# A change to a kernel

A Trainium2 kernel in raw Bass. Each change is traced through the code before it is run; then its result is given, and at the end why.

## The inputs

The reference program's inputs, by name, type and shape:

~~~text
L0_attn_x: float32 [2, 2048, 256]
L0_attn_qkv_w: float32 [256, 768]
L0_attn_qkv_b: float32 [768]
L0_attn_out_w: float32 [256, 256]
L0_attn_out_b: float32 [256]
L0_ffn_g1: float32 [256]
L0_ffn_be1: float32 [256]
L0_ffn_mix_w: float32 [256, 256]
L0_ffn_mix_b: float32 [256]
L0_ffn_g2: float32 [256]
L0_ffn_be2: float32 [256]
L0_ffn_router_w: float32 [256, 8]
L0_ffn_w1: float32 [8, 256, 1024]
L0_ffn_b1: float32 [8, 1024]
L0_ffn_w2: float32 [8, 1024, 256]
L0_ffn_b2: float32 [8, 256]
~~~

## The kernel

This version passes the check below. Parts that the changes do not touch are left out, as marked.

~~~python
import concourse.bass as bass
from concourse import mybir
from contextlib import ExitStack
F32 = mybir.dt.float32
BF16 = mybir.dt.bfloat16
I32 = mybir.dt.int32
U32 = mybir.dt.uint32
ALU = mybir.AluOpType
ACT = mybir.ActivationFunctionType
AX = mybir.AxisListType
B, S, D = 2, 2048, 256
H, HD = 16, 16
E, F = 8, 1024
P = 128
BH = B * H
T = B * S
NT = T // P
KT = S // P
QC = S // 512
KC = D // P
GT = 4
GROUPS = NT // GT
# ... lines 23 to 30 left out
UNITS = H // QUAD
REGION = T + P
ROW = D + 2
TILES = 71
EARLY = 36
EARLY_GROUPS = GROUPS - 2
SLOT_TILES = 6
class Mem:
    def __init__(self, nc, stack):
        self.nc, self.stack = nc, stack
    def sb(self, name, shape, dtype):
        return self.stack.enter_context(self.nc.sbuf_tensor(name, shape, dtype))
    def ps(self, name, shape, dtype=F32):
        return self.stack.enter_context(self.nc.psum_tensor(name, shape, dtype))
    def sem(self, name):
        return self.stack.enter_context(self.nc.semaphore(name))
class Chain:
    def __init__(self, engine, sem, base=0):
        self.engine, self.sem, self.base, self.n = engine, sem, base, 0
    def then(self, instruction):
        instruction.then_inc(self.sem, 1)
        self.n += 1
        self.engine.wait_ge(self.sem, self.base + self.n)
def constants(nc, dram, keep):
    with ExitStack() as stack:
# ... lines 56 to 61 left out
        loaded = m.sem("co_loaded")
        turned = m.sem("co_turned")
        with nc.Block() as block:
            @block.sync
            def _(sp):
                sp.wait_ge(zeroed, 1)
                sp.dma_start(b_in[0:lines, :], dram["b1"].rearrange("e (c p) -> (e c) p", p=P)
                             ).then_inc(loaded, 16)
            @block.tensor
            def _(pe):
                pe.wait_ge(filled, 4)
                pe.wait_ge(loaded, 16)
                nc.tensor.transpose(p_b[:, :], b_in[:, :], keep["identity"][:, :]).then_inc(turned, 1)
            @block.vector
            def _(dve):
                nc.vector.memset(b_in[:, :], 0.0).then_inc(zeroed, 1)
                dve.wait_ge(turned, 1)
                nc.vector.tensor_copy(keep["b1"][:, :, :].rearrange("p e c -> p (e c)"), p_b[:, 0:lines])
            @block.gpsimd
            def _(pool):
                for tile in (keep["identity"], keep["identity16"]):
                    nc.gpsimd.memset(tile[:, :], 0.0).then_inc(filled, 1)
                pool.wait_ge(filled, 2)
                for tile in (keep["identity"], keep["identity16"]):
                    nc.gpsimd.affine_select(out=tile[:, :], in_=tile[:, :], compare_op=ALU.not_equal, fill=1.0,
                                            base=0, pattern=[[-1, P]], channel_multiplier=1).then_inc(filled, 1)
def project(nc, dram, keep, hi_all, squares, key_sum, select):
    with ExitStack() as stack:
# ... lines 90 to 97 left out
        x_in = m.sb("x_in", [P, 2, GT, D], F32)
# ... lines 99 to 105 left out
        loaded_x = [m.sem(f"pj_loaded_x{i}") for i in range(2)]
# ... lines 107 to 120 left out
        stored = [m.sem(f"pj_stored{i}") for i in range(4)]
        x_rows = dram["x"].rearrange("b s c -> (b s) c")
        identity, v_all = keep["identity"], keep["v_all"]
        with nc.Block() as block:
            def store_parts(sp, b, c):
                for ft in range(4):
# ... lines 127 to 129 left out
                    sp.dma_start(dram["qk"][ft // 2][0, rows, cols], hi_all[:, ft, bass.ds(b * S + c * 512, 512)]
                                 ).then_inc(stored[ft], 16)
                    sp.dma_start(dram["qk"][ft // 2][1:, rows, cols].rearrange("t r n -> r t n"), lower[:, ft, :, :]
                                 ).then_inc(stored[ft], 16)
            @block.sync
            def _(sp):
                sp.dma_start(raw[:, 0:KC, :], dram["qkv_w"].rearrange("(s p) n -> p s n", p=P)).then_inc(loaded_w, 16)
                sp.dma_start(raw[:, KC, :], dram["qkv_b"].partition_broadcast(P)).then_inc(loaded_w, 16)
                sp.dma_start(trig[:, :, :, :].rearrange("p t h j -> p (t h j)"),
                             dram["trig"].partition_broadcast(P)).then_inc(loaded_w, 16)
                sp.sem_inc(x_turned, 4)
                for i in range(4):
                    sp.sem_inc(stored[i], 32)
                def load_x(u, g):
                    sp.dma_start(x_in[:, u, :, :], x_rows[bass.ds(g * 512, 512), :].rearrange("(a p) n -> p a n", p=P)
                                 ).then_inc(loaded_x[u], 16)
                load_x(0, 0)
                with sp.Fori(0, B) as b:
                    for c in range(QC):
                        sp.wait_ge(x_turned, b * (2 * QC) + 2 * c + 4)
                        load_x((c + 1) % 2, b * QC + c + 1 if c < QC - 1 else b * -QC + QC)
                        if c == 0:
                            continue
                        store_parts(sp, b, c - 1)
                    store_parts(sp, b, QC - 1)
                for i in range(4):
                    sp.wait_ge(stored[i], 32 * (GROUPS + 1))
            @block.vector
            def _(dve):
# ... lines 159 to 207 left out
            def _(act):
                act.sem_inc(xT_ready[0], 1)
                act.wait_ge(bias_ready, 1)
                def copy_xT(u, g):
                    act.wait_ge(x_turned, g * 2 + 1 + 4)
                    nc.scalar.activation(xT[:, u, 0, :], p_x[0][:, :], ACT.Identity).then_inc(xT_ready[0], 1)
                copy_xT(0, 0)
                with act.Fori(0, B) as b:
                    for c in range(QC):
                        for ft in range(5):
                            if ft < 4:
# ... lines 219 to 221 left out
                                total = key_sum[:, ft - 2, bass.ds(b * QC + c, 1)] if ft >= 2 else None
                                nc.scalar.activation(hi, p_qk[ft][:, :], ACT.Identity, bias=bias_qk[:, ft:ft + 1],
                                                     accum_out=total).then_inc(hi_ready, 1)
                            if ft > 0:
                                at = b * (4 * QC) + 4 * c + ft - 1
                                act.wait_ge(rest_ready, at + 1 + 4)
                                act.wait_ge(stored[ft - 1], b * (32 * QC) + 32 * c + 32)
# ... lines 229 to 232 left out
            def _(pool):
# ... lines 234 to 256 left out
            def _(pe):
# ... lines 258 to 261 left out
                def turn_x(u, pairs, g):
                    pe.wait_ge(loaded_x[u], pairs * 16 + 16)
# ... lines 264 to 293 left out
def load_head(engine, dram, bh, q_rows, k_rows, loaded):
    for n, (part_q, part_k) in enumerate(zip(Q_ORDER, K_ORDER)):
        rows = slice(n * HD, (n + 1) * HD)
        engine.dma_start(q_rows[rows, :], dram["qk"][0][part_q, bass.ds(bh * HD, HD), :]).then_inc(loaded, 16)
        engine.dma_start(k_rows[rows, :], dram["qk"][1][part_k, bass.ds(bh * HD, HD), :]).then_inc(loaded, 16)
def maxima(nc, dram, keep):
    with ExitStack() as stack:
# ... lines 301 to 310 left out
        loaded = m.sem("mx_loaded")
# ... lines 312 to 317 left out
        stored = m.sem("mx_stored")
        p_turn = p_s[0][:, 0:P // 2].bitcast(BF16)
        with nc.Block() as block:
            @block.sync
            def _(sp):
                wide = sp.value_load(keep["wide"][0:1, 0:1], min_val=0, max_val=P)
                with sp.If(wide > 0):
                    sp.sem_inc(stored, 16)
                    sp.sem_inc(parts_turned, 1)
                    with sp.Fori(0, BH) as bh:
                        sp.wait_ge(parts_turned, bh + 1)
                        load_head(sp, dram, bh, q_rows, k_rows, loaded)
                        sp.wait_ge(row_ready, bh + 1)
                        sp.dma_start(dram["negmax"][bass.ds(bh, 1), :, :].rearrange("o t (a n) -> (o t a) n", n=P),
                                     turned[:, :]).then_inc(stored, 16)
                    sp.wait_ge(stored, 16 * (BH + 1))
            @block.tensor
            def _(pe):
                wide = pe.value_load(keep["wide"][0:1, 0:1], min_val=0, max_val=P)
                with pe.If(wide > 0):
                    with pe.Fori(0, BH) as bh:
                        pe.wait_ge(loaded, (bh + 1) * (16 * 12))
                        for qt in range(KT):
                            if qt >= 2:
                                pe.wait_ge(reduced, bh * KT + qt - 1)
                            for c in range(QC):
                                last = nc.tensor.matmul(p_s[qt % 2][:, c * 512:(c + 1) * 512],
                                                        q_rows[0:ROWS, qt * P:(qt + 1) * P],
                                                        k_rows[0:ROWS, c * 512:(c + 1) * 512], start=True, stop=True)
                            last.then_inc(scored, 1)
                        pe.wait_ge(parts_ready, bh + 1)
                        nc.tensor.transpose(p_turn, columns[:, :],
                                            keep["identity16"][:, :]).then_inc(parts_turned, 1)
                        pe.wait_ge(row_ready, bh + 1)
            @block.vector
            def _(dve):
                wide = dve.value_load(keep["wide"][0:1, 0:1], min_val=0, max_val=P)
                with dve.If(wide > 0):
                    nc.vector.memset(columns[:, :], 0.0)
                    with dve.Fori(0, BH) as bh:
                        steps = Chain(dve, split, bh * 4)
                        for qt in range(KT):
                            dve.wait_ge(scored, bh * KT + qt + 1)
                            nc.vector.tensor_reduce(negmax[:, qt:qt + 1], p_s[qt % 2][:, :], AX.X, ALU.max, negate=True
                                                    ).then_inc(reduced, 1)
                        dve.wait_ge(reduced, bh * KT + KT)
                        dve.wait_ge(parts_turned, bh + 1)
                        steps.then(nc.vector.tensor_copy(parts[:, 0, :], negmax[:, :]))
                        steps.then(nc.vector.tensor_tensor(rest1[:, :], negmax[:, :], parts[:, 0, :], ALU.subtract))
                        steps.then(nc.vector.tensor_copy(parts[:, 1, :], rest1[:, :]))
                        steps.then(nc.vector.tensor_tensor(rest2[:, :], rest1[:, :], parts[:, 1, :], ALU.subtract))
                        nc.vector.tensor_copy(parts[:, 2, :], rest2[:, :]).then_inc(parts_ready, 1)
                        dve.wait_ge(parts_turned, bh + 2)
                        dve.wait_ge(stored, bh * 16 + 16)
                        nc.vector.tensor_copy(turned[:, :], p_turn[0:PARTS * KT, :]).then_inc(row_ready, 1)
def bounds(nc, dram, keep, hi_all, squares, key_sum, select):
    with ExitStack() as stack:
# ... lines 375 to 388 left out
        step = m.sem("bd_step")
# ... lines 390 to 398 left out
        stored = m.sem("bd_stored")
        with nc.Block() as block:
            @block.gpsimd
            def _(pool):
                nc.gpsimd.memset(zeros[:, :].bitcast(U32), 0).then_inc(zeroed, 1)
            @block.sync
            def _(sp):
                load_k(sp, dram, keep, 0, 0)
                sp.wait_ge(zeroed, 1)
                sp.dma_start(dram["negmax"][:, 1:, :].rearrange("h t n -> h (t n)"), zeros[:, :]).then_inc(stored, 16)
                sp.wait_ge(mid_ready, 1)
                for b in range(B):
                    sp.dma_start(dram["negmax"][b * H:(b + 1) * H, 0, :], negmid[32 * b:32 * b + H, :]
                                 ).then_inc(stored, 16)
                sp.wait_ge(stored, 16 * (1 + B))
            @block.tensor
            def _(pe):
                def per_head(dst, b, weights, moving, sem):
                    for c in range(QC):
                        tok = slice(b * S + c * 512, b * S + (c + 1) * 512)
                        for kc in range(KC):
                            last = nc.tensor.matmul(dst[32 * b:32 * b + 32, c * 512:(c + 1) * 512],
                                                    weights(kc, b), moving(kc, tok),
                                                    start=(kc == 0), stop=(kc == KC - 1))
                    last.then_inc(sem, 1)
                for b in range(B):
                    per_head(p_k, b, lambda kc, b: select[:, kc, :], lambda kc, t: squares[:, 2 + kc, t], k_normed)
                for b in range(B):
                    per_head(p_q, b, lambda kc, b: select[:, kc, :], lambda kc, t: squares[:, kc, t], q_normed)
                pe.wait_ge(longest_ready, 1)
                pe.wait_ge(mean_ready, 1)
                for b in range(B):
                    per_head(p_k, b, lambda kc, b: key_mean[:, kc, b, :], lambda kc, t: hi_all[:, kc, t], averaged)
                pe.wait_ge(narrow_ready, 1)
                nc.tensor.matmul(p_q[:, 0:1], ones[:, :], narrow[:, :], start=True, stop=True).then_inc(counted, 1)
            @block.scalar
            def _(act):
                act.wait_ge(longest_ready, 1)
                act.wait_ge(q_normed, B)
                nc.scalar.activation(bound[:, :], p_q[0:R, :], ACT.Sqrt, scale=longest[:, 0:1]
                                     ).then_inc(bound_ready, 1)
            @block.vector
            def _(dve):
# ... lines 442 to 453 left out
                dve.wait_ge(k_normed, B)
                v.tensor_reduce(longest[:, :], p_k[0:R, :], AX.X, ALU.max).then_inc(longest_ready, 1)
                dve.wait_ge(bound_ready, 1)
                dve.wait_ge(averaged, B)
# ... lines 458 to 465 left out
def inverse_root(dve, steps, out, var, w):
    v, half, y = dve, w["half"], out
# ... lines 468 to 470 left out
    for _ in range(2):
# ... lines 472 to 478 left out
ROOT_STEPS = 2 + 2 * 3 + 4
LN_SCALE_STEPS = 1 + 3 + ROOT_STEPS + 1
LN_STEPS = LN_SCALE_STEPS + 1
def norm_stats(dve, inp, w, tiles):
    for a in tiles:
        last = dve.bn_stats(w["stats"][:, a, :], inp[:, a, :])
    return last
# ... lines 486 to 488 left out
def norm_factors(dve, steps, w):
    stats = w["stats"]
    dve.tensor_tensor(w["mean2"], stats[:, :, 1], stats[:, :, 4], ALU.add)
    dve.scalar_tensor_tensor(w["var"], stats[:, :, 2], D * EPS, stats[:, :, 5], ALU.add, ALU.add)
    steps.then(dve.tensor_tensor(w["apart"], stats[:, :, 1], stats[:, :, 4], ALU.subtract))
    steps.then(dve.scalar_tensor_tensor(w["apart"], w["apart"], 0.25, w["apart"], ALU.mult, ALU.mult))
    steps.then(dve.scalar_tensor_tensor(w["var"], w["var"], 1.0 / D, w["apart"], ALU.mult, ALU.add))
    inverse_root(dve, steps, w["rstd"], w["var"], w)
    steps.then(dve.scalar_tensor_tensor(w["shift"], w["mean2"], -0.5, w["rstd"], ALU.mult, ALU.mult))
def layer_norm(dve, steps, out, inp, w):
    norm_scale(dve, steps, inp, w)
    for a in range(GT):
        last = dve.tensor_scalar(out[:, a, :], inp[:, a, :], w["rstd"][:, a:a + 1], w["shift"][:, a:a + 1],
                                 ALU.mult, ALU.add)
    steps.then(last)
def norm_scratch(m, name, tiles=GT):
    w = {"stats": m.sb(name + "_stats", [P, tiles, 6], F32),
         "bits": m.sb(name + "_bits", [P, tiles], I32)}
    for n in ("var", "apart", "mean2", "rstd", "shift", "half", "t"):
        w[n] = m.sb(f"{name}_{n}", [P, tiles], F32)
    return {n: t[tuple(slice(None) for _ in t.shape)] for n, t in w.items()}
# ... lines 510 to 514 left out
def attend_route_experts(nc, dram, keep):
# ... lines 516 to 522 left out
    FIRST = (2, 0, 1)
    JOBS = 10
    OUT_AT = {14: (0, 0), 16: (0, 2), 18: (1, 0), 20: (1, 2)}
    NORM_AT = {48: 0, 52: 1}
# ... lines 527 to 533 stand in the diff
        k_rows = keep["k_rows"]
        probs_at = BH * KT * HD
        q_at = probs_at + RING * PAIR * 512
        probs = keep["w2_place"][:, probs_at:q_at].rearrange("p (r n) -> p r n", r=RING)
# ... lines 538 to 549 left out
        rows = {n: m.sb("rt_" + n, [P, D], F32) for n in ("out_b", "g1", "be1", "mix_b", "g2", "be2")}
        x_in = m.sb("rt_x_in", [P, GT, D], F32)
        x1 = m.sb("rt_x1", [P, GT, D], F32)
        norm1 = m.sb("rt_norm1", [P, GT, D], F32)
        total = m.sb("rt_total", [P, GT, D], F32)
# ... lines 555 to 557 left out
        w = norm_scratch(m, "rt_ln")
# ... lines 559 to 586 left out
        W1_RING = 3
        XR = SLOT_TILES
        room = keep["place"]
        at_quad, at_v, at_probs = 2 * S, 2 * S * UNITS, 2 * S * UNITS + probs_at
# ... lines 591 to 618 left out
        loaded_x = m.sem("rt_loaded_x")
        constants_ready = m.sem("rt_constants_ready")
        carry_ready = m.sem("rt_carry_ready")
        step = m.sem("rt_step")
        x_biased = m.sem("rt_x_biased")
# ... lines 624 to 627 left out
        kept_stored = m.sem("rt_kept_stored")
# ... lines 629 to 633 left out
        placed = m.sem("rt_placed")
        scattered = m.sem("rt_scattered")
        sent = m.sem("rt_sent")
# ... lines 637 to 642 stand in the diff
        loaded_rows = [m.sem(f"ex_loaded_rows{r}") for r in range(XR)]
        loaded_b2 = m.sem("ex_loaded_b2")
        x_turned = m.sem("ex_x_turned")
# ... lines 646 to 651 left out
        added = m.sem("ex_added")
        x_rows = dram["x"].rearrange("b s c -> (b s) c")
        v_all = keep["v_all"]
        identity = keep["identity"]
        STEPS = 3 * LN_STEPS + 19
        LAST = GROUPS - 1
# ... lines 658 to 664 stand in the diff
        def held_before(n):
            earlier = [m for m in range(n) if slot(m) == slot(n)]
            return earlier[-1] if earlier else max(m for m in range(NB) if slot(m) == slot(n)) - NB
# ... lines 668 to 677 left out
        def spread(name):
            return rows[name][:, :].unsqueeze(1).broadcast_to([P, GT, D])
        def first_job(i):
            return (i - 1) * JOBS
        with nc.Block() as block:
            @block.sync
            def _(sp):
# ... lines 685 to 706 left out
                def load_x(i):
                    sp.wait_ge(x_biased, i + 1)
                    sp.dma_start(x_in[:, :, :], x_rows[bass.ds(i * 512, 512), :].rearrange("(a p) n -> p a n", p=P)
                                 ).then_inc(loaded_x, 16)
                def keep_sum(i):
                    sp.wait_ge(kept, i + 2)
                    sp.dma_start(dram["rows_out"][bass.ds(i * 512, 512), :].rearrange("(a p) n -> p a n", p=P),
                                 total[:, :, :]).then_inc(kept_stored, 16)
# ... lines 715 to 746 left out
                def load_rows(i, r):
                    row = sp.value_load(keep["tile_row"][0:1, bass.ds(i, 1)], min_val=0, max_val=E * REGION - P)
                    if not (isinstance(i, int) and i < XR):
                        sp.wait_ge(added, i * 16 - XR * 16 + 16)
                    sp.dma_start(rows_now[:, r, :], dram["rows_in"][bass.ds(row, P), :]).then_inc(loaded_rows[r], 16)
                def load_w1(i, u):
                    e = sp.value_load(keep["tile_expert"][0:1, bass.ds(i, 1)], min_val=0, max_val=E - 1)
                    src = dram["w1"][bass.ds(e, 1), :, :].rearrange("o (s p) n -> p (o s) n", p=P)
                    if not (isinstance(i, int) and i < W1_RING):
                        sp.wait_ge(hidden, i * 2 - W1_RING * 2 + 2)
                    sp.dma_start(w1_now[u][:, :, :], src).then_inc(loaded_w1[u], 16)
# ... lines 758 to 766 left out
                for q in range(UNITS):
                    load_q(1, QC - 1, q, LAST * UNITS + q)
                    repack(LAST * UNITS + q - 2)
                load_x(LAST)
                load_w2(0)
                load_w2(1)
                sp.wait_ge(scored, 2 * NG + LAST * NB + 2 * NG)
                load_w2(2)
                load_w2(3)
                keep_sum(LAST - 1)
                sp.wait_ge(planned, 1)
                sp.wait_ge(v_copied, GROUPS * UNITS)
                load_w1(0, 0)
                load_w1(1, 1)
                sp.wait_ge(scored, 2 * NG + LAST * NB + 3 * NG)
                load_w2(4)
                load_w2(5)
                repack(GROUPS * UNITS - 2)
                sp.wait_ge(sent, EARLY_GROUPS + 1)
                sp.wait_ge(weighed, LAST * NR + 3 * KT + LEAD)
                for r in range(XR):
                    load_rows(r, r)
                sp.wait_ge(scored, 2 * NG + LAST * NB + NB)
                load_w1(2, 2)
                sp.wait_ge(weighed, GROUPS * NR + LEAD)
                sp.dma_start(b2[:, :, :], dram["b2"].partition_broadcast(P)).then_inc(loaded_b2, 16)
                repack(GROUPS * UNITS - 1)
                for r in range(W1_RING, XR):
# ... lines 795 to 817 stand in the diff
                    pool.wait_ge(weighed, unit * KT + KT)
# ... lines 819 to 830 stand in the diff
                                                ).then_inc(total_ready, 1)
                        pool.wait_ge(total_ready, i * 2 + 1)
                        nc.gpsimd.tensor_tensor(total[:, :, :], total[:, :, :], spread("mix_b"), ALU.add
                                                ).then_inc(total_ready, 1)
                        pool.wait_ge(x2_ready, i + 1)
                        nc.gpsimd.tensor_tensor(total[:, :, :], x1[:, :, :], x2[:, :, :], ALU.add
                                                ).then_inc(kept, 1)
                        pool.wait_ge(norm2_ready, i + 1)
                        nc.gpsimd.tensor_tensor(sent_rows[:, 1, :, 0:D], norm1[:, :, :], spread("be2"), ALU.add
# ... lines 840 to 862 left out
                g.iota(pad_home[:, :, :], pattern=[[P, E], [0, 2]], base=2 * T, channel_multiplier=1
# ... lines 864 to 869 left out
                copy_v(0, (0, 0))
                for q in range(1, UNITS):
                    copy_v(q, (0, q))
                copy_v(UNITS, (1 // QC, 0))
                pool.wait_ge(loaded_w, 16 * 9)
                pool.sem_inc(kept, 1)
# ... lines 876 to 891 stand in the diff
                    pool.wait_ge(x_turned, i + 1)
                    nc.gpsimd.tensor_tensor(biased[:, :], b2[:, bass.ds(e, 1), :].rearrange("p o n -> p (o n)"),
                                            rows_now[:, r, D + 1:D + 2].broadcast_to([P, D]), ALU.mult
# ... lines 895 to 899 left out
                    if not (isinstance(i, int) and i == 0):
                        pool.wait_ge(added, i * 16)
                    nc.gpsimd.tensor_tensor(spare_y[:, :], zero_rows[:, 0:1], zero_rows[:, 1:2], ALU.add)
                    nc.gpsimd.indirect_dma_start(
                        out=dram["rows_out"], in_=y[:, u, :], in_offset=None,
                        out_offset=bass.IndirectOffsetOnAxis(ap=rows_now[:, r, D:D + 1].bitcast(U32), axis=0),
                        compute_op=ALU.add
                    ).then_inc(added, 16)
                def send_last(k):
                    if k == 0:
                        pool.wait_ge(placed, LAST + 1)
# ... lines 911 to 918 left out
                for turn in range(TAIL_TURNS + 1):
                    for r in range(XR):
                        i = turn * XR + r
# ... lines 922 to 924 left out
                        if i == SEND_AFTER + GT:
                            pool.wait_ge(scattered, GROUPS * (16 * 2 * GT))
                            pool.sem_inc(sent, 1)
                with pool.Fori(TAIL_TURNS + 1, EARLY_TURNS) as turn:
                    for r in range(XR):
                        finish(turn * XR + r, r)
                pool.wait_ge(planned, 2)
                pool.wait_ge(kept_stored, 16 * (GROUPS + 1))
                with pool.Fori(EARLY_TURNS, TURNS - 1) as turn:
                    for r in range(XR):
                        finish(turn * XR + r, r)
                for i in range((TURNS - 1) * XR, TILES):
                    finish(i, i % XR)
                pool.wait_ge(added, TILES * 16)
            @block.scalar
            def _(act):
                def exponentials(i, routed):
                    for n in range(NB):
                        act.wait_ge(scored, i * NB + scored_before(n) + 2 * NG)
# ... lines 944 to 950 stand in the diff
                    nc.scalar.activation(prob[:, :, :], logit[:, :, :], ACT.Exp).then_inc(router_exp, 1)
                def silu(i, r):
                    u = r % 2
                    e = act.value_load(keep["tile_expert"][0:1, bass.ds(i, 1)], min_val=0, max_val=E - 1)
                    act.wait_ge(y_done, i + 1)
                    for fc in range(FC):
                        if fc % (FC // 2) == 0:
                            act.wait_ge(hidden, i * 2 + 1 + fc // (FC // 2))
                        last = nc.scalar.activation(hT[:, u, fc, :], p_h[u][:, fc, :], ACT.Silu,
                                                    bias=keep["b1"][:, bass.ds(e, 1), fc])
                        if fc % (FC // 2) == FC // 2 - 1:
                            last.then_inc(h_ready, 1)
                def copy_xT(i, r):
                    act.wait_ge(x_turned, i + 1)
                    nc.scalar.activation(xT[:, r % 2, :, :], p_x[:, :, :], ACT.Identity).then_inc(xT_ready, 1)
                def scale_y(i, r):
                    u = r % 2
                    act.wait_ge(y_done, i + 3)
                    if not (isinstance(i, int) and i < 2):
                        act.wait_ge(added, i * 16 - 16)
                    nc.scalar.activation(y[:, u, :], p_y[u][:, :], ACT.Identity, scale=rows_now[:, r, D + 1:D + 2]
                                         ).then_inc(y_scaled, 1)
                def tile(turn, r, left):
                    i = turn * XR + r
                    if left > 1:
                        silu(i + 1, (r + 1) % XR)
                    if left > 3:
                        copy_xT(i + 3, (r + 3) % XR)
                    scale_y(i, r)
                exponentials(0, False)
                for i in range(1, GROUPS):
# ... lines 982 to 989 left out
                for turn in range(TAIL_TURNS):
                    for r in range(XR):
                        tile(turn, r, TILES)
                        if turn * XR + r == ROUTER_AFTER:
                            router(LAST)
                with act.Fori(TAIL_TURNS, EARLY_TURNS - 1) as turn:
                    for r in range(XR):
                        tile(turn, r, TILES)
                act.wait_ge(planned, 2)
                with act.Fori(EARLY_TURNS - 1, TURNS - 1) as turn:
                    for r in range(XR):
# ... lines 1001 to 1006 stand in the diff
                    q, g = n // NG, n % NG
                    if g == 0 or n == 2:
                        pe.wait_ge(loaded_k[q], (i // QC) * (16 * 6) + 16 * (6 if q == 0 else 7))
# ... lines 1010 to 1027 left out
                def turn(src, kc, job):
# ... lines 1029 to 1056 left out
                def route(i, at, job):
                    if at in OUT_AT:
                        half, first = OUT_AT[at]
# ... lines 1060 to 1066 left out
                    elif at in MIX_AT:
                        half, first = MIX_AT[at]
                        return product(mix_w, turned, (2 * half, 2 * half + 1), D, job, (first, first + 1))
                    elif at in SENT_AT:
                        pe.wait_ge(norm2_ready, i + 1)
                        turn(sent_rows[:, 0, :, 0:D], SENT_AT[at], job)
# ... lines 1073 to 1075 left out
                    elif at == COUNT_AT:
# ... lines 1077 to 1080 left out
                def attend(i, routed, is_last, job):
                    for n in range(NB):
# ... lines 1083 to 1090 left out
                        if routed:
                            job = job + route(i - 1, n, job)
                    return job
                pe.sem_inc(o_copied, 1)
                pe.sem_inc(small_read, 1)
                for n in FIRST:
                    score(0, n)
# ... lines 1098 to 1104 stand in the diff
                    if not (isinstance(i, int) and i == 0):
                        pe.wait_ge(xT_ready, i)
                    for kc in range(KC):
                        last = nc.tensor.transpose(p_x[:, kc, :], rows_now[:, r, kc * P:(kc + 1) * P], identity[:, :])
                    last.then_inc(x_turned, 1)
                def hide(turn, r, i):
                    u, slot = r % 2, r % W1_RING
                    pe.wait_ge(xT_ready, i + 1)
                    pe.wait_ge(loaded_w1[slot], turn * (16 * (XR // W1_RING)) + 16 * (r // W1_RING) + 16)
# ... lines 1114 to 1131 left out
                def tile(turn, r, left, between=None):
                    i = turn * XR + r
# ... lines 1134 to 1149 left out
                pe.wait_ge(o_copied, GROUPS * UNITS + 1)
# ... lines 1151 to 1169 left out
            def _(dve):
# ... lines 1171 to 1177 left out
                def copy_out(i, q):
# ... lines 1179 to 1190 left out
                    v.tensor_tensor(o_sb[q % 2][:, :], o_sb[q % 2][:, :], den[:, :], ALU.mult).then_inc(o_normed, 1)
                def route(i, steps, job, beside):
# ... lines 1193 to 1195 left out
                    def add_total(out, half):
                        job.arrived()
                        tiles = slice(2 * half, 2 * half + 2)
                        v.tensor_tensor(out[:, tiles, :], small[:, :].rearrange("p (a n) -> p a n", a=2),
                                        total[:, tiles, :], ALU.add).then_inc(small_read, 1)
                    dve.wait_ge(x_biased, i + 2)
# ... lines 1202 to 1212 left out
                    if not beside:
                        dve.wait_ge(norm1_ready, i + 1)
                        v.tensor_tensor(total[:, :, :], x1[:, :, :], norm1[:, :, :], ALU.add).then_inc(total_ready, 1)
# ... lines 1216 to 1227 left out
                    else:
                        v.tensor_tensor(total[:, :, :], x1[:, :, :], x2[:, :, :], ALU.add).then_inc(kept, 1)
# ... lines 1230 to 1279 left out
                    for n in range(2):
                        last = v.tensor_tensor(picked[:, n, :, :], chosen[:, n, :, :], place[:, :, :], ALU.mult)
# ... lines 1282 to 1288 left out
                v.tensor_scalar(carry[:, :], iota_e[:, :], float(REGION), None, ALU.mult).then_inc(carry_ready, 1)
# ... lines 1290 to 1294 left out
                for i in range(1, LAST):
                    job = Job(first_job(i))
                    steps = Chain(dve, step, (i - 1) * STEPS)
                    copy_out(i - 1, UNITS - 1)
                    route(i - 1, steps, job, True)
                    assert job.n == JOBS and steps.n == STEPS, (job.n, steps.n)
                job = Job(first_job(LAST))
                steps = Chain(dve, step, (LAST - 1) * STEPS)
                copy_out(LAST - 1, UNITS - 1)
                making = Chain(dve, made)
                plan_early(nc, dve, making, carry, keep, scratch, planned)
                route(LAST - 1, steps, job, True)
                job = Job(first_job(GROUPS))
                steps = Chain(dve, step, LAST * STEPS)
# ... lines 1309 to 1314 stand in the diff
    steps.then(v.scalar_tensor_tensor(count[:, :], iota_e[:, :], -float(REGION), carry[:, :], ALU.mult, ALU.add))
    steps.then(v.tensor_scalar(tiles_i[:, :], count[:, :], float(up), None, ALU.add))
    steps.then(v.tensor_scalar(tiles_i[:, :], tiles_i[:, :], 7, None, ALU.logical_shift_right))
    steps.then(v.tensor_copy(tiles[:, :], tiles_i[:, :]))
def running_sum(v, steps, scratch):
    tiles, cum, cum2 = scratch["tiles"], scratch["cum"], scratch["cum2"]
    steps.then(v.tensor_copy(cum[:, :], tiles[:, :]))
# ... lines 1322 to 1332 left out
def add_jumps(v, steps, jump, scratch):
    passed, row, iota_t = scratch["passed"], scratch["row"], scratch["iota_t"]
    steps.then(v.tensor_tensor(passed[:, :, :], passed[:, :, :],
                               jump[:, :].unsqueeze(1).broadcast_to([P, EARLY, E]), ALU.mult))
    steps.then(v.tensor_reduce(row[:, :], passed[:, :, :], AX.X, ALU.add))
    steps.then(v.scalar_tensor_tensor(row[:, :], iota_t[:, :], float(P), row[:, :], ALU.mult, ALU.add))
def plan_early(nc, dve, steps, carry, keep, scratch, planned):
    v = nc.vector
    count, tiles, used, row = (scratch[n] for n in ("count", "tiles", "used", "row"))
# ... lines 1342 to 1344 left out
    steps.then(v.tensor_tensor(used[:, :], tiles[:, :], cum[:, :], ALU.subtract))
    steps.then(v.tensor_scalar(used[:, :], used[:, :], float(EARLY), 0.0, ALU.add, ALU.max))
    steps.then(v.tensor_tensor(used[:, :], used[:, :], tiles[:, :], ALU.min))
    steps.then(v.tensor_scalar(count[:, :], tiles[:, :], -float(P), float(REGION), ALU.mult, ALU.add))
    add_jumps(v, steps, count, scratch)
    v.tensor_copy(keep["tile_row"][:, 0:EARLY], row[:, :]).then_inc(planned, 1)
def plan_rest(nc, dve, steps, carry, keep, scratch, ended, planned):
    v = nc.vector
    count, tiles, used, row = (scratch[n] for n in ("count", "tiles", "used", "row"))
    rest = TILES - EARLY
    v.tensor_copy(keep["ends"][:, :], carry[:, :]).then_inc(ended, 1)
    count_tiles(v, steps, carry, scratch, P - 1)
    steps.then(v.tensor_tensor(tiles[:, :], tiles[:, :], used[:, :], ALU.subtract))
    cum = running_sum(v, steps, scratch)
    find_experts(v, steps, cum, scratch, keep["tile_expert"][:, EARLY:TILES])
    steps.then(v.tensor_tensor(count[:, 0:E - 1], used[:, 1:E], used[:, 0:E - 1], ALU.subtract))
    steps.then(v.tensor_tensor(count[:, 0:E - 1], count[:, 0:E - 1], tiles[:, 0:E - 1], ALU.subtract))
    steps.then(v.tensor_scalar(count[:, E - 1:E], tiles[:, E - 1:E], -1.0, None, ALU.mult))
    steps.then(v.tensor_scalar(count[:, :], count[:, :], float(P), float(REGION), ALU.mult, ALU.add))
    add_jumps(v, steps, count, scratch)
    steps.then(v.scalar_tensor_tensor(row[:, :], used[:, 0:1].broadcast_to([P, EARLY]), float(P), row[:, :],
# ... lines 1366 to 1434 stand in the diff
        keep = {
            "identity": m.sb("identity", [P, P], F32),
            "identity16": m.sb("identity16", [P, P], BF16),
            "ends": m.sb("ends", [P, E], I32),
            "tile_expert": m.sb("tile_expert", [P, TILES], I32),
            "tile_row": m.sb("tile_row", [P, TILES], I32),
# ... lines 1441 to 1451 left out
        with ExitStack() as first:
            f = Mem(nc, first)
            hi_all = keep["w2_place"][:, BH * KT * HD:].bitcast(BF16).rearrange("p (k n) -> p k n", k=4)
            squares = keep["w1_place"][:, 2 * T:4 * T].bitcast(BF16).rearrange("p (k n) -> p k n", k=4)
            key_sum = f.sb("key_sum", [P, KC, GROUPS], F32)
            select = f.sb("select", [P, KC, 32], BF16)
            project(nc, dram, keep, hi_all, squares, key_sum, select)
# ... lines 1459 to 1465 stand in the diff
          'w1': 'L0_ffn_w1', 'b1': 'L0_ffn_b1', 'w2': 'L0_ffn_w2', 'b2': 'L0_ffn_b2'}
def _trig_table():
    import numpy as np
    inv_freq = (1.0 / 10000.0 ** (np.arange(0, HD, 2, dtype=np.float32) / np.float32(HD))).astype(np.float32)
    angle = np.arange(H, dtype=np.float32)[:, None] * inv_freq[None, :]
    return np.stack([np.cos(angle), np.sin(angle)]).astype(np.float32).reshape(-1)
def kernel(**inputs):
# ... lines 1473 to 1477 left out
    arrays, dram = {}, {}
# ... lines 1479 to 1481 left out
    for name, a in arrays.items():
        dram[name[3:]] = nc.dram_tensor(name, a.shape, _mybir.dt.from_np(a.dtype), kind="ExternalInput").ap()
    dram["out"] = nc.dram_tensor("out_0", (B, S, D), F32, kind="ExternalOutput").ap()
    dram["qk"] = [nc.dram_tensor(f"{n}_parts", (PARTS, BH * HD, S), BF16, kind="Internal").ap() for n in "qk"]
    dram["negmax"] = nc.dram_tensor("negmax", (BH, PARTS, S), BF16, kind="Internal").ap()
    dram["rows_in"] = nc.dram_tensor("rows_in", (E * REGION, ROW), F32, kind="Internal").ap()
    dram["rows_out"] = nc.dram_tensor("rows_out", (2 * T + E * P, D), F32, kind="Internal").ap()
    dram["kept"] = nc.dram_tensor("kept", (T, D), F32, kind="Internal").ap()
# ... lines 1490 to 1492 left out
~~~

## The check

Each version is built for the chip and then run in the instruction-level simulator with its race detector on. The run must end, and the outputs must be finite and agree with the reference within bounds. A version can fail by a data race, a semaphore race, a deadlock, NaN or inf, wrong values, a read of memory that it has not written, or a refusal by the build. The simulator fills memory that was never written with NaN and refuses most reads of bytes that still belong to an earlier tile. The race detector takes semaphore waits and drains, with what follows from them, as order. Queue order serves between TensorE's matmuls and transposes, except in the row-tile case below; on another engine it does not order a compute instruction's write after an earlier compute instruction's read, whatever the distance. It also counts as data races, when nothing orders them, two engines on one PSUM bank and 32-partition quadrant, reads included; two matmuls from different row tiles of one tiling mode into one bank and quadrant; and two Pool instructions in which different Q7 cores both read or both write the same 16 partitions, the cores being counted from each operand's start partition. A wait on an engine's compute instruction covers its earlier compute instructions. Most reads of SBUF or PSUM bytes last written under another tensor's name are refused, padding included.

## Change 1, to the kernel above

~~~diff
--- before.py
+++ after.py
@@ -527,7 +527,7 @@
     MIX_AT = {56: (0, 0), 58: (0, 2), 60: (1, 0), 62: (1, 2)}
     SENT_AT = {80: 0, 84: 1}
     ROUTER_AT = {88: 0, 90: 4}
-    COUNT_AT = 114
+    COUNT_AT = 118
     assert NB % RING == 2 and NB % BUFFERS == 2
     with ExitStack() as stack:
         m = Mem(nc, stack)
@@ -637,6 +637,19 @@
         padded = m.sem("rt_padded")
         made = m.sem("rt_made")
         ended = m.sem("rt_ended")
+        PIECES = NT // GT
+        BY_ACT = 3
+        final = room[:, at_quad:at_quad + NT * D].rearrange("p (a n) -> p a n", a=NT)
+        w_final = norm_scratch(m, "cb_ln", NT)
+        loaded_sum = [m.sem(f"cb_loaded{g}") for g in range(PIECES)]
+        step_final = m.sem("cb_step")
+        normed_act = m.sem("cb_normed_act")
+        normed_dve = m.sem("cb_normed_dve")
+        stored = m.sem("cb_stored")
+        sums = dram["rows_out"][0:T, :].rearrange("(p a) n -> p a n", p=P)
+        out_rows = dram["out"].rearrange("b s c -> (b s) c").rearrange("(p a) n -> p a n", p=P)
+        def piece(g):
+            return slice(g * GT, (g + 1) * GT)
         planned = m.sem("ex_planned")
         loaded_w2 = m.sem("ex_loaded_w2")
         loaded_w1 = [m.sem(f"ex_loaded_w1_{u}") for u in range(W1_RING)]
@@ -658,7 +671,7 @@
         EARLY_TURNS, TURNS = EARLY // XR, -(-TILES // XR)
         TAIL_TURNS = 3
         TAIL_AT = {2: (14, 16), 3: (18, 20), 9: (48,), 10: (52,), 11: (56, 58), 12: (60, 62),
-                   17: (80,), 18: (84,), 19: (88, 90), 26: (114,)}
+                   17: (80,), 18: (84,), 19: (88, 90), 26: (118,)}
         ROUTER_AFTER, SEND_AFTER = 10, 15
         def slot(n):
             return n % RING if n < NB - 2 else n % RING + 2
@@ -795,23 +808,41 @@
                     load_w1(r, r % W1_RING)
                 def load_turn(turn, tiles):
                     for r in range(tiles):
+                        load_rows(turn * XR + r, r)
                         load_w1(turn * XR + r, r % W1_RING)
-                        load_rows(turn * XR + r, r)
-                with sp.Fori(1, EARLY_TURNS) as turn:
+                with sp.Fori(1, TAIL_TURNS + 1) as turn:
                     load_turn(turn, XR)
                 keep_sum(LAST)
-                sp.wait_ge(ended, 1)
-                for e in range(E):
+                def pad(e):
                     end = sp.value_load(keep["ends"][0:1, e:e + 1], min_val=0, max_val=E * REGION - P)
                     sp.dma_start(dram["rows_in"][bass.ds(end, P), 0:D], zero_rows[:, :]).then_inc(padded, 16)
                     sp.dma_start(dram["rows_in"][bass.ds(end, P), D:ROW], pad_home[:, e, :].bitcast(F32)
                                  ).then_inc(padded, 16)
+                sp.wait_ge(ended, 1)
+                for turn in range(TAIL_TURNS + 1, EARLY_TURNS):
+                    for r in range(XR):
+                        load_rows(turn * XR + r, r)
+                        load_w1(turn * XR + r, r % W1_RING)
+                        if (turn - TAIL_TURNS - 1) * XR + r < E:
+                            pad((turn - TAIL_TURNS - 1) * XR + r)
                 sp.wait_ge(padded, 32 * E)
                 sp.wait_ge(sent, GROUPS + 1)
                 sp.wait_ge(planned, 2)
                 with sp.Fori(EARLY_TURNS, TURNS - 1) as turn:
                     load_turn(turn, XR)
                 load_turn(TURNS - 1, TILES - (TURNS - 1) * XR)
+                sp.wait_ge(added, TILES * 16)
+                for g in range(PIECES):
+                    sp.dma_start(final[:, piece(g), :], sums[:, piece(g), :]).then_inc(loaded_sum[g], 16)
+                def store(g):
+                    sp.dma_start(out_rows[:, piece(g), :], final[:, piece(g), :]).then_inc(stored, 16)
+                for k in range(PIECES - BY_ACT):
+                    sp.wait_ge(normed_dve, k + 1)
+                    store(BY_ACT + k)
+                    if k % 2 == 0 and k // 2 < BY_ACT:
+                        sp.wait_ge(normed_act, k // 2 + 1)
+                        store(k // 2)
+                sp.wait_ge(stored, 16 * PIECES)
             @block.gpsimd
             def _(pool):
                 def copy_v(unit, heads):
@@ -819,12 +850,12 @@
                     nc.gpsimd.tensor_copy(v_one[heads[1] % 2][:, :, :, 0:HD],
                                           v_all[:, bass.ds(heads[0] * H + heads[1] * QUAD, QUAD), :, :]
                                           ).then_inc(v_copied, 1)
+                def add_bias(i):
+                    pool.wait_ge(loaded_x, i * 16 + 16)
+                    pool.wait_ge(kept_stored, i * 16 + 16)
+                    nc.gpsimd.tensor_tensor(total[:, :, :], x_in[:, :, :], spread("out_b"), ALU.add
+                                            ).then_inc(x_biased, 1)
                 def route(i, q):
-                    if q == 0:
-                        pool.wait_ge(loaded_x, i * 16 + 16)
-                        pool.wait_ge(kept_stored, i * 16 + 16)
-                        nc.gpsimd.tensor_tensor(total[:, :, :], x_in[:, :, :], spread("out_b"), ALU.add
-                                                ).then_inc(x_biased, 1)
                     if q == 1:
                         pool.wait_ge(norm1_ready, i + 1)
                         nc.gpsimd.tensor_tensor(total[:, :, :], x1[:, :, :], norm1[:, :, :], ALU.add
@@ -876,16 +907,14 @@
                 pool.sem_inc(sent, 1)
                 pool.sem_inc(x_biased, 1)
                 pool.sem_inc(kept_stored, 16)
-                for i in range(1, GROUPS - 1):
+                add_bias(0)
+                for i in range(1, GROUPS):
                     for q in range(UNITS):
-                        copy_v(i * UNITS + q + 1, ((i + (q + 1) // UNITS) // QC, (q + 1) % UNITS))
+                        if i < LAST or q + 1 < UNITS:
+                            copy_v(i * UNITS + q + 1, ((i + (q + 1) // UNITS) // QC, (q + 1) % UNITS))
+                        if q == UNITS - 1:
+                            add_bias(i)
                         route(i - 1, q)
-                for q in range(UNITS):
-                    if q + 1 < UNITS:
-                        copy_v(LAST * UNITS + q + 1, (B - 1, q + 1))
-                    else:
-                        route(LAST, 0)
-                    route(LAST - 1, q)
                 def finish(i, r):
                     u = r % 2
                     e = pool.value_load(keep["tile_expert"][0:1, bass.ds(i, 1)], min_val=0, max_val=E - 1)
@@ -944,7 +973,7 @@
                         act.wait_ge(weighed, i * NR + rounds_reading(held_before(n)) + LEAD)
                         nc.scalar.activation(probs[:, slot(n), :], p_s[n % BUFFERS][:, :], ACT.Exp
                                              ).then_inc(exp_done, 1)
-                        if routed and n == 96:
+                        if routed and n == 104:
                             router(i - 1)
                 def router(i):
                     act.wait_ge(shifted, i + 1)
@@ -1001,6 +1030,12 @@
                         tile(turn, r, TILES)
                 for i in range((TURNS - 1) * XR, TILES):
                     tile(TURNS - 1, i % XR, TILES - i)
+                act.wait_ge(step_final, LN_SCALE_STEPS)
+                for a in range(BY_ACT * GT):
+                    last = nc.scalar.activation(final[:, a, :], final[:, a, :], ACT.Identity,
+                                                bias=w_final["shift"][:, a:a + 1], scale=w_final["rstd"][:, a:a + 1])
+                    if a % GT == GT - 1:
+                        last.then_inc(normed_act, 1)
             @block.tensor
             def _(pe):
                 def score(i, n):
@@ -1098,7 +1133,7 @@
                 attend(0, False, False, 0)
                 pe.wait_ge(loaded_w, 16 * 9)
                 pe.wait_ge(constants_ready, 8)
-                with pe.Fori(1, GROUPS - 1) as i:
+                for i in range(1, GROUPS - 1):
                     attend(i, True, False, first_job(i))
                 def turn_x(turn, r, i):
                     pe.wait_ge(loaded_rows[r], turn * 16 + 16)
@@ -1309,6 +1344,18 @@
                 copy_out(LAST, UNITS - 1)
                 route(LAST, steps, job, False)
                 plan_rest(nc, dve, making, carry, keep, scratch, ended, planned)
+                final_steps = Chain(dve, step_final)
+                for g in range(PIECES):
+                    dve.wait_ge(loaded_sum[g], 16)
+                    last = norm_stats(v, final, w_final, range(g * GT, (g + 1) * GT))
+                final_steps.then(last)
+                norm_factors(v, final_steps, w_final)
+                assert final_steps.n == LN_SCALE_STEPS, final_steps.n
+                for a in range(BY_ACT * GT, NT):
+                    last = v.tensor_scalar(final[:, a, :], final[:, a, :], w_final["rstd"][:, a:a + 1],
+                                           w_final["shift"][:, a:a + 1], ALU.mult, ALU.add)
+                    if a % GT == GT - 1:
+                        last.then_inc(normed_dve, 1)
 def count_tiles(v, steps, carry, scratch, up):
     iota_e = scratch["iota_e"]
     count, tiles_i, tiles = scratch["count"], scratch["tiles_i"], scratch["tiles"]
@@ -1366,69 +1413,6 @@
                                       ALU.mult, ALU.add))
     v.tensor_scalar(keep["tile_row"][:, EARLY:TILES], row[:, 0:rest], carry[:, E - 1:E], None, ALU.min
                     ).then_inc(planned, 1)
-def combine(nc, dram):
-    HALF = NT // 2
-    PIECES = NT // GT
-    BY_ACT = (range(0, HALF), range(0, HALF // 2))
-    BY_DVE = (range(0), range(HALF // 2, HALF))
-    with ExitStack() as stack:
-        m = Mem(nc, stack)
-        total = m.sb("cb_total", [P, NT, D], F32)
-        w = [norm_scratch(m, f"cb_ln{half}", HALF) for half in range(2)]
-        loaded = [m.sem(f"cb_loaded{g}") for g in range(PIECES)]
-        step = m.sem("cb_step")
-        normed_act = m.sem("cb_normed_act")
-        normed_dve = m.sem("cb_normed_dve")
-        stored = m.sem("cb_stored")
-        sums = dram["rows_out"][0:T, :].rearrange("(p a) n -> p a n", p=P)
-        out_rows = dram["out"].rearrange("b s c -> (b s) c").rearrange("(p a) n -> p a n", p=P)
-        STEPS = LN_SCALE_STEPS
-        def piece(g):
-            return slice(g * GT, (g + 1) * GT)
-        with nc.Block() as block:
-            @block.sync
-            def _(sp):
-                for g in range(PIECES):
-                    sp.dma_start(total[:, piece(g), :], sums[:, piece(g), :]).then_inc(loaded[g], 16)
-                def store(g):
-                    sp.dma_start(out_rows[:, piece(g), :], total[:, piece(g), :]).then_inc(stored, 16)
-                for g in range(HALF // GT):
-                    sp.wait_ge(normed_act, g + 1)
-                    store(g)
-                for g in range(HALF // GT // 2):
-                    sp.wait_ge(normed_dve, g + 1)
-                    store(HALF // GT + HALF // GT // 2 + g)
-                    sp.wait_ge(normed_act, HALF // GT + g + 1)
-                    store(HALF // GT + g)
-                sp.wait_ge(stored, 16 * PIECES)
-            @block.vector
-            def _(dve):
-                v = nc.vector
-                steps = Chain(dve, step)
-                for half in range(2):
-                    tiles = total[:, half * HALF:(half + 1) * HALF, :]
-                    for g in range(HALF // GT):
-                        dve.wait_ge(loaded[half * HALF // GT + g], 16)
-                        last = norm_stats(v, tiles, w[half], range(g * GT, (g + 1) * GT))
-                    steps.then(last)
-                    norm_factors(v, steps, w[half])
-                    assert steps.n == STEPS * (half + 1), steps.n
-                    for a in BY_DVE[half]:
-                        last = v.tensor_scalar(tiles[:, a, :], tiles[:, a, :], w[half]["rstd"][:, a:a + 1],
-                                               w[half]["shift"][:, a:a + 1], ALU.mult, ALU.add)
-                        if a % GT == GT - 1:
-                            last.then_inc(normed_dve, 1)
-            @block.scalar
-            def _(act):
-                for half in range(2):
-                    tiles = total[:, half * HALF:(half + 1) * HALF, :]
-                    act.wait_ge(step, STEPS * (half + 1))
-                    for a in BY_ACT[half]:
-                        last = nc.scalar.activation(tiles[:, a, :], tiles[:, a, :], ACT.Identity,
-                                                    bias=w[half]["shift"][:, a:a + 1],
-                                                    scale=w[half]["rstd"][:, a:a + 1])
-                        if a % GT == GT - 1:
-                            last.then_inc(normed_act, 1)
 def program(nc, dram):
     with ExitStack() as stack:
         m = Mem(nc, stack)
@@ -1459,7 +1443,6 @@
             bounds(nc, dram, keep, hi_all, squares, key_sum, select)
         maxima(nc, dram, keep)
         attend_route_experts(nc, dram, keep)
-        combine(nc, dram)
 _NAMES = {'x': 'L0_attn_x', 'qkv_w': 'L0_attn_qkv_w', 'qkv_b': 'L0_attn_qkv_b', 'out_w': 'L0_attn_out_w',
           'out_b': 'L0_attn_out_b', 'g1': 'L0_ffn_g1', 'be1': 'L0_ffn_be1', 'mix_w': 'L0_ffn_mix_w',
           'mix_b': 'L0_ffn_mix_b', 'g2': 'L0_ffn_g2', 'be2': 'L0_ffn_be2', 'router_w': 'L0_ffn_router_w',
~~~

### Trace

1. Hunks in order.
   - `COUNT_AT` 114 → 118, `TAIL_AT[26]` likewise.
   - New names in `attend_route_experts`: `final`, a view of `room`; `w_final`; twelve semaphores; `sums`; `out_rows`.
   - SP: `load_rows` before `load_w1`; turns 4 and 5 unrolled with `pad(e)` between loads; `keep_sum(LAST)` and the wait on `ended` moved earlier; final loads and stores appended.
   - Pool: `add_bias(i)` taken out of `route`, run at q = 3 of iteration i.
   - ACT: router at n = 104 instead of 96; final normalisation of 12 tiles.
   - PE: `Fori` becomes a Python loop.
   - DVE: final statistics and 20 tiles.
   - `combine` and its call removed.

2. Count position. Does 118 still match one job per group? Both `COUNT_AT` and `TAIL_AT[26]` say 118, so the tail meets the same branch, and the DVE assertion on `JOBS` is independent of position. NB is 128 if two key tiles are taken per round (16 × 16 / 2), so 118 is inside the group. The omitted constant does not allow more certainty, though the old 114 also fits.

3. Router at n = 104. ACT waits on `shifted`, fed by the PE jobs at 88 and 90 through DVE. PE can block at 118 waiting for DVE's choice, which needs `router_exp`. ACT reaches the router after the exponential of round 104, whose score PE issued before 118. The chain is 90 → DVE → ACT at 104 → DVE → PE at 118, with no backward edge.

4. PE unrolling. `attend(i, True, False, first_job(i))` now gets ints 1..6. The expression `(i // QC) * (16 * 6)` gives 0 for 1..3 and 96 for 4..6, as the register form did. Tests such as `isinstance(i, int) and i == 0` do not fire for i ≥ 1. Closed.

5. `add_bias`, counts. GROUPS = 8, LAST = 7. Initially `x_biased` = 1, `kept_stored` = 16, `kept` = 1.
   - `add_bias(0)` waits `loaded_x` 16 and `kept_stored` 16, giving `x_biased` 2. DVE's route(0) waits for i + 2 = 2.
   - i = 3, q = 3: `copy_v(16)`, `add_bias(3)` waits `loaded_x` 64 and `kept_stored` 64, which is the initial 16 plus sums 0, 1, 2. `route(2, 3)` follows.
   - i = 7, q = 3: no `copy_v`, `add_bias(7)`, `route(6, 3)`: exactly the old tail order.

   There are eight increments in total, none doubled.

6. Does `add_bias(i)` wait on something issued after it on Pool? `keep_sum(i-1)` needs `kept` ≥ i + 1. The increment stands in the `q == 1` block: the lines from `total_ready` through `wait_ge(x2_ready, i + 1)` to `.then_inc(kept, 1)` run on at one indentation with no gap. That block precedes q = 3. While Pool blocks, `copy_v(i*4+4)` is already issued, so PE can finish group i and start the first unit of the next. SP's middle loop, with its `load_x` and `keep_sum` places, is left out. The printed last group issues `load_x(LAST)` and `keep_sum(LAST-1)` within its own group, which suits the moved add. This remains a risk that cannot be read off.

7. Does the early write to `total` hit a reader? DVE's `add_total` reads `total` before `x2_ready`; Pool then overwrites it and raises `kept`; the DMA reads it and raises `kept_stored`, which `add_bias` waits for at full count. `x_in` is reloaded only after `x_biased`. Closed.

8. SP load order. For tile i, `load_rows` waits `added` ≥ 16(i − 5), and `load_w1` waits `hidden` ≥ 2i − 4. At i = 6: `added` 16, `hidden` 8. At the time of the first wait, rows and weights of tiles 0..5 are requested. Tile 0's completion needs at most a few tiles ahead (ACT copies tile 3's transpose during tile 0). At i = 30 the wait is for tile 24, with 29 and earlier loaded. No cycle.

9. Wait on `ended` before tile 24 is loaded: can DVE reach it? Read as tile numbers, the key 26 would need tile 26 and would deadlock. But PE and ACT unroll 18 tail tiles, ACT runs the router after tile 10, and Pool starts sending after tile 15. The logits (key 19) must precede the router at 10, so keys count half tiles and key 26 is about tile 13. SP requests tiles up to 23 before its wait on `ended`. `keep_sum(LAST)` needs the mix jobs at keys 11 and 12, about tile 6. `ended` is raised at the head of `plan_rest`, after `route(LAST)`. The suspicion closes, given that reading of the keys.

10. Pads. Turn 4 covers e = 0..5 and turn 5 covers e = 6, 7: eight, so 32·E = 256 is reached. Do they race with the row loads? Early tiles are whole tiles of the early plan's counts, below the final ends; a pad writes [end, end + 128). Last groups' scatters also write below end. The old code likewise had loads 30..35 possibly in flight beside pads, and disjoint addresses are what separates them.

11. `final` is `room[:, 4096:12288]`: 32 × 256 = 8192 floats. With QUAD = 4, `at_v` = 16384, so it lies in the first part, where expert buffers may live. SP overwrites it after `added` ≥ 71·16.
    - The last indirect DMA follows `y_scaled`, hence ACT's scale, hence PE's last matmuls.
    - DVE's planning is covered by `planned` ≥ 2, pad sources by `padded`.
    - Pool's bias product is added into `y` by Pool and waited for on `y_ready` before the last DMA.
    - Pool's `spare_y` addition precedes the last DMA without a printed increment; its place and `zero_rows`' place are left out, so an overlap cannot be shown.

12. DRAM input. `rows_out[0:T]` is written by the kept sums and by accumulates. Pool waited `kept_stored` 144 before tile 36, and SP waits for all 71 accumulates. The Trainium skill ("DMA: Bandwidth & Descriptors") says the full completion count means the data has landed. Each `loaded_sum[g]` has a single DMA, so no shared count.

13. Final norm. DVE waits all eight loads; the last `bn_stats` closes step 1, then three steps, the root and the shift, giving `LN_SCALE_STEPS`, also asserted. Every dependent DVE read passes a `Chain` wait, as the skill's VectorE page demands for same-engine read-after-write. ACT waits the same count, so `rstd` and `shift` are ready and all statistics reads are over. ACT takes tiles 0..11 (three increments), DVE 12..31 (five). They write disjoint tiles in SBUF, legal on both.

14. Stores. k = 0: pieces 3, 0; k = 1: 4; k = 2: 5, 1; k = 3: 6; k = 4: 7, 2. All eight are stored and `stored` reaches 128. The old final waits and `combine`'s semaphores leave together.

15. Space and semaphores. `w_final` adds 768 + 8 × 128 = 1792 bytes per partition while the attention scratch is live. The total cannot be formed from the printed lines. Twelve more semaphores look harmless.

16. Weighing. No printed line shows a fault. The riskiest new access is the load into `final` over expert memory, closed by `sp.wait_ge(added, TILES * 16)` and the chains behind it. Remaining doubts are SP's unseen middle loop, `spare_y`, and 1.8 KiB of space. The forecast is a pass.

Verdict before the run: it passes the check (chance of passing: 75 in 100).

### Result

The version passed the check. It also gave the right result on a Trainium2 chip.

## Why change 1 passed

A near version deadlocked:

~~~text
DeadlockException: Deadlock detected!
simulate(): machine quiescent with 15 timeline(s) still parked — deadlock:
  The program has branches, so an instruction said to be still to come may never run.
  Core 0: DVE is stuck at I-29819 (TensorTensor, kernel.py:1312): at_small_done (Sem163) is 79 and must be >= 80. Everything found on this core that
~~~

From that version to this one:

~~~diff
--- before.py
+++ after.py
@@ -672,5 +672,5 @@
         TAIL_TURNS = 3
         TAIL_AT = {2: (14, 16), 3: (18, 20), 9: (48,), 10: (52,), 11: (56, 58), 12: (60, 62),
-                   17: (80,), 18: (84,), 19: (88, 90), 26: (114,)}
+                   17: (80,), 18: (84,), 19: (88, 90), 26: (118,)}
         ROUTER_AFTER, SEND_AFTER = 10, 15
         def slot(n):
~~~

The easiest break is the move of the count job from 114 to 118, because the position stands in two places. Groups 0 to 6 are routed inside `attend`, which compares `at` with `COUNT_AT`. Group 7 has no following attention, so PE routes it from `TAIL_AT`, and key 26 must carry the same number. Here `COUNT_AT = 118` and `26: (118,)` agree.

The near version kept `26: (114,)`. In `route`, 114 is then in none of `OUT_AT`, `NORM_AT`, `MIX_AT`, `SENT_AT` or `ROUTER_AT`, nor is it `COUNT_AT`. PE therefore does no count product for the last group, and the build raises nothing.

DVE still expects it: `Job(first_job(GROUPS))` starts at 7 × 10 = 70, and `JOBS` is 10, so its last wait is for 80. The message says just that: `at_small_done` "is 79 and must be >= 80". The missing increment is the count job's, since only that tuple differs and the version with 118 in it passes.

The rule comes from the code: each position that one engine dispatches on must match the constant tested. The build assertion on `JOBS` counts DVE's side alone.

Of the rest, the reuse of `room` and the final normalisation are ordered by printed waits, apart from the left-out places that the trace names: `final` is loaded after `sp.wait_ge(added, TILES * 16)`, and both normalising engines wait for all `LN_SCALE_STEPS`.

The trace in hindsight. The forecast was right. Step 2 decided it: it matched `COUNT_AT` with `TAIL_AT[26]` and noted that DVE's `JOBS` assertion does not depend on the position. It did not work out the 79 against 80 that a mismatch gives.

Steps 2, 3, 4, 6, 9 and 11 rest partly on left-out lines: the value of NB, the router's chain, the body of `attend`, SP's middle loop, the meaning of the tail keys, and the place of `zero_rows`. The pass settles, for the simulator, the doubts over SP's middle loop, over `spare_y` beside `final`, and over the 1792 added bytes. The chip run gave the right result as well.

To carry over. When a job's position constant moves in a kernel whose last group is driven by a separate table, check that the table holds the new number. A position that matches no branch may drop the job silently, while the consumer's counted wait still includes it.
